# A change to a kernel

A Trainium2 kernel in raw Bass. Each change is traced through the code before it is run; then its result is given, and at the end why.

## The kernel

This version passes the check below. Parts that the changes do not touch are left out, as marked.

~~~python
import concourse.bass as bass
from concourse import mybir
from contextlib import ExitStack
FP32 = mybir.dt.float32
F32R = mybir.dt.float32r
U8 = mybir.dt.uint8
ALU = mybir.AluOpType
ACT = mybir.ActivationFunctionType
P = 128
EPS = 1e-5
MASKED = 1e30
def build_gnn_layer(nc, x, adj, ln1_g, ln1_b, ln2_g, ln2_b, wq, bq, wk, bk, wv, bv, wo, bo,
                    w1, b1, w2, b2, out):
    G, S, H = x.shape
    HEADS = 8
    D = H // HEADS
    FF = w1.shape[1]
    KT = H // P
    HPT = P // D
    FT = FF // P
    PAIRS = G // 2
    T2 = 2 * S
    BG = 4
    TB = BG * S
    BLOCKS = G // BG
    SCALE = float(D) ** -0.5
    assert S == P and H == 2 * P and HPT == 4 and FT == 8
    ctx = ExitStack()
    with ctx:
        def sb(name, shape, dt=FP32):
            return ctx.enter_context(nc.sbuf_tensor(name, shape, dt))
        def sem(name):
# ... lines 33 to 49 stand in the diff
        qkv_bias = sb("qkv_bias", [P, 3, KT])
        mlp_bias = sb("mlp_bias", [P, FT])
        bv_wide = sb("bv_wide", [P, KT, P])
        bo_rows = sb("bo_rows", [P, H])
        b2_rows = sb("b2_rows", [P, H])
        out_bias = sb("out_bias", [P, H])
        ident = sb("ident", [P, P])
        minus_half = sb("minus_half", [P, BG])
        stats = sb("stats", [P, 2, 6])
        mv = sb("mv", [P, 2, 2])
        var_eps = sb("var_eps", [P, 2])
        rstd = sb("rstd", [P, 2])
# ... lines 62 to 92 stand in the diff
        o_ps = bank[7][:, 0:H].rearrange("p (k q) -> p k q", k=KT)
        wo_ps = bank[7][:, H:2 * H]
        t2_ps = [bank[k] for k in range(KT)]
        h_ps = [bank[2], bank[3]]
        y_ps = [bank[4 + j][:, 0:H] for j in range(BG)]
        wait_taken = sem("wait_taken")
        x_in = sem("x_in")
        adj_in = sem("adj_in")
        qkv_in = sem("qkv_in")
        small_in = sem("small_in")
        rows_in = sem("rows_in")
        wo_in = sem("wo_in")
# ... lines 105 to 108 left out
        kz_zero = sem("kz_zero")
# ... lines 110 to 112 left out
        mlp_lo = sem("mlp_lo")
        bias_mm = sem("bias_mm")
        bias_done = sem("bias_done")
# ... lines 116 to 123 left out
        mask_done = sem("mask_done")
        xb_done = sem("xb_done")
        t_done = sem("t_done")
# ... lines 127 to 137 stand in the diff
        e_done = sem("e_done")
# ... lines 139 to 148 stand in the diff
        mv2_done = sem("mv2_done")
        var2_done = sem("var2_done")
        rstd2_done = sem("rstd2_done")
        nx2_done = sem("nx2_done")
        xb2_done = sem("xb2_done")
        t2_mm = sem("t2_mm")
        n2_hi_done = sem("n2_hi_done")
        n2_lo_done = sem("n2_lo_done")
        w1_mm = sem("w1_mm")
        gelu_done = sem("gelu_done")
        h_hi_done = sem("h_hi_done")
        h_lo_done = sem("h_lo_done")
        w2_mm = sem("w2_mm")
        y_out = sem("y_out")
        def wait(eng, s, value):
            if not isinstance(value, int) or value > 0:
                eng.wait_ge(s, value)
        def apart(dve):
            dve.sem_inc(wait_taken, 1)
        block = ctx.enter_context(nc.Block())
        @block.sync
        def _(sp):
            x_pairs = x.rearrange("g p c -> p g c")
            out_blocks = out.rearrange("g p c -> p g c")
# ... lines 173 to 186 stand in the diff
                    .then_inc(out_done, 16)
            sp.wait_ge(out_done, 16 * BLOCKS)
        @block.gpsimd
        def _(pool):
# ... lines 191 to 195 left out
            nc.gpsimd.memset(minus_half[:, :], -0.5).then_inc(consts, 1)
            pool.wait_ge(consts, 2)
            for n, row in enumerate((bo, b2)):
                dst = (bo_rows, b2_rows)[n]
                nc.gpsimd.dma_start(dst[:, :], row.partition_broadcast(P)).then_inc(rows_in, 16)
            def inv_std(i):
                wait(pool, var_done, i + 1)
                wait(pool, nx_done, i)
                nc.gpsimd.tensor_tensor(rstd[:, :], var_eps[:, :], minus_half[:, 0:2], ALU.pow)\
                    .then_inc(rstd_done, 1)
            def normalise(g):
                for k in range(KT):
                    wait(pool, rinv_done, 2 * g + k + 1)
                    wait(pool, pt_mm, 2 * g)
                    hs = slice(HPT * k, HPT * k + HPT)
                    nc.gpsimd.tensor_tensor(p_sb[:, hs, :], e_sb[:, hs, :],
                                            rinv[:, hs].unsqueeze(2).to_broadcast([P, HPT, S]),
                                            ALU.mult).then_inc(p_done, 1)
            def add_out_bias(i):
                wait(pool, nx_done, i + 1)
# ... lines 216 to 227 stand in the diff
            pool.wait_ge(bo_done, 1)
            add_out_bias(0)
            pair(0, 2)
            with nc.gpsimd.Fori(1, PAIRS - 2) as i:
# ... lines 232 to 247 stand in the diff
                add_mlp_bias(t)
        @block.scalar
        def _(act):
            for n, w in enumerate((wq, wk, wv)):
                act.dma_start(qkv_raw[:, n, :, :], w.rearrange("(k p) n -> p k n", p=P))\
# ... lines 253 to 260 left out
            for n in range(3):
                for k in range(KT):
                    nc.scalar.activation(wqkv_hi[:, n, k, :], qkv_raw[:, n, k, :], ACT.Copy,
# ... lines 264 to 286 stand in the diff
                nc.scalar.activation(v_sb[:, :, :], v_ps, ACT.Copy).then_inc(v_out, 1)
            def exps(g, heads):
                for h in heads:
                    wait(act, z_done, HEADS * g + h + 1)
                    if h == 0:
                        wait(act, p_done, 2 * g)
# ... lines 293 to 320 stand in the diff
                                     scale=ln_cols[:, 2, k:k + 1]).then_inc(mlp_hi, 1)
            nc.scalar.activation(w2_hi[:, :, :], w2_raw, ACT.Copy).then_inc(mlp_hi, 1)
            pair(0, True, False)
# ... lines 324 to 350 stand in the diff
                    nc.vector.bn_stats(stats[:, j, :], xs[:, 2 * i + j, :]).then_inc(stats_done, 1)
                for j in range(2):
                    wait(dve, stats_done, 2 * i + j + 1)
                    apart(dve)
                    nc.vector.bn_aggr(mv[:, j, :], stats[:, j, :]).then_inc(mv_done, 1)
                wait(dve, mv_done, 2 * i + 2)
                wait(dve, rstd_done, i)
                nc.vector.tensor_scalar(var_eps[:, :], mv[:, :, 1], EPS, None, ALU.add)\
                    .then_inc(var_done, 1)
            def pair_norm(i):
                wait(dve, rstd_done, i + 1)
                wait(dve, t_done, i)
                for j in range(2):
# ... lines 364 to 373 stand in the diff
                    if h % HPT == 0:
                        wait(dve, s_mm, 2 * g + h // HPT + 1)
                        apart(dve)
                    nc.vector.tensor_tensor_reduce(
                        out=z_neg[:, h, :], in0=s_ps[h // HPT][:, h % HPT, :], in1=mask_add[:, j, :],
                        scale=-SCALE, scalar=3e38, op0=ALU.add, op1=ALU.min,
                        accum_out=min_z[:, h:h + 1]).then_inc(z_done, 1)
            def reciprocals(g, k):
# ... lines 382 to 413 stand in the diff
            dve.wait_ge(qkv_in, 48)
            dve.wait_ge(small_in, 128)
            for n in range(3):
                for k in range(KT):
                    dve.wait_ge(w_hi, n * KT + k + 1)
                    nc.vector.scalar_tensor_tensor(
                        out=wqkv_lo[:, n, k, :], in0=qkv_raw[:, n, k, :], scalar=ln_cols[:, 0, k:k + 1],
                        in1=wqkv_hi[:, n, k, :].bitcast(FP32), op0=ALU.mult, op1=ALU.subtract).then_inc(w_lo, 1)
            dve.wait_ge(bias_mm, 1)
            bias_ps = bank[7]
            nc.vector.tensor_tensor(qkv_bias[:, :, :], bias_ps[:, 0:3 * KT].rearrange("p (n k) -> p n k", n=3),
                                    bias_cols[:, :, :], ALU.add).then_inc(bias_done, 1)
            lower_half(0)
            dve.wait_ge(bias_done, 1)
            for k in range(KT):
# ... lines 429 to 440 stand in the diff
            dve.wait_ge(mlp_in, 32)
            for k in range(KT):
                dve.wait_ge(mlp_hi, k + 1)
                nc.vector.scalar_tensor_tensor(
                    out=w1_lo[:, k, :], in0=w1_raw[:, k, :], scalar=ln_cols[:, 2, k:k + 1],
                    in1=w1_hi[:, k, :].bitcast(FP32), op0=ALU.mult, op1=ALU.subtract).then_inc(mlp_lo, 1)
            dve.wait_ge(mlp_hi, KT + 1)
            nc.vector.tensor_tensor(w2_lo[:, :, :], w2_raw, w2_hi[:, :, :].bitcast(FP32), ALU.subtract)\
                .then_inc(mlp_lo, 1)
# ... lines 450 to 490 stand in the diff
                for j in range(BG):
                    wait(dve, stats2_done, BG * t + j + 1)
                    apart(dve)
                    nc.vector.bn_aggr(mv2[:, j, :], stats2[:, j, :]).then_inc(mv2_done, 1)
                wait(dve, mv2_done, BG * t + BG)
                nc.vector.tensor_scalar(var_eps2[:, :], mv2[:, :, 1], EPS, None, ALU.add)\
                    .then_inc(var2_done, 1)
            def block_norm(t):
                wait(dve, rstd2_done, t + 1)
                wait(dve, t2_mm, KT * t)
                for j in range(BG):
# ... lines 502 to 512 stand in the diff
                wait(dve, w2_mm, FT * t + f - 1)
                nc.vector.tensor_copy(h_hi[:, u, :], h_sb[:, u, :]).then_inc(h_hi_done, 1)
                wait(dve, h_hi_done, FT * t + f + 1)
                nc.vector.tensor_tensor(h_lo[:, u, :], h_sb[:, u, :], h_hi[:, u, :].bitcast(FP32),
                                        ALU.subtract).then_inc(h_lo_done, 1)
            def outputs(t):
                wait(dve, w2_mm, FT * t + FT)
                wait(dve, xb2_done, t + 1)
# ... lines 521 to 546 stand in the diff
            def split_product(dst, hi, lo, rhs_hi, rhs_lo, ks):
                terms = [(a, b, k) for a, b in ((hi, rhs_hi), (hi, rhs_lo), (lo, rhs_hi)) for k in ks]
                for n, (a, b, k) in enumerate(terms):
                    mm = nc.tensor.matmul(dst, a(k), b(k), start=(n == 0), stop=(n == len(terms) - 1))
# ... lines 551 to 577 stand in the diff
                    toks = slice(j * S, (j + 1) * S)
                    mm = split_product(v_ps[:, j, :], lambda k: nt_hi[:, k, toks],
                                       lambda k: nt_lo[:, k, toks], lambda k: wqkv_hi[:, 2, k, :],
                                       lambda k: wqkv_lo[:, 2, k, :], range(KT))
# ... lines 582 to 637 stand in the diff
            pe.wait_ge(qkv_in, 48)
            pe.wait_ge(small_in, 128)
            bias_ps = bank[7]
            for n in range(3):
                for m in range(KT):
                    for k in range(KT):
                        mm = nc.tensor.matmul(bias_ps[:, n * KT + m:n * KT + m + 1],
                                              qkv_raw[:, n, k, m * P:(m + 1) * P], ln_cols[:, 1, k:k + 1],
                                              start=(k == 0), stop=(k == KT - 1))
# ... lines 647 to 653 stand in the diff
                mm = nc.tensor.matmul(wo_ps, bv_wide[:, k, :], wo_sb[:, k, :], start=(k == 0), stop=(k == KT - 1))
            mm.then_inc(bo_mm, 1)
            pe.wait_ge(mlp_in, 32)
            pe.wait_ge(bo_done, 1)
            for f in range(FT):
                for k in range(KT):
# ... lines 660 to 673 stand in the diff
                for k in range(KT):
                    for j in range(BG):
# ... lines 676 to 712 stand in the diff
    from concourse import mybir
# ... lines 714 to 738 left out
~~~

## The check

Each version is built for the chip and then run in the instruction-level simulator with its race detector on. The run must end, and the outputs must be finite and agree with the reference within bounds. A version can fail by a data race, a semaphore race, a deadlock, NaN or inf, wrong values, a read of memory that it has not written, or a refusal by the build. The simulator fills memory that was never written with NaN and refuses most reads of bytes that still belong to an earlier tile.

## Change 1, to the kernel above

~~~diff
--- before.py
+++ after.py
@@ -33,17 +33,21 @@
             return ctx.enter_context(nc.semaphore(name))
         xs = sb("xs", [P, G, H])
         adj_u8 = sb("adj_u8", [P, G, S], U8)
-        qkv_raw = sb("qkv_raw", [P, 3, KT, H])
+        first_f32 = sb("first_f32", [P, 3 * KT * H])
+        qkv_raw = first_f32[:, :].rearrange("p (n k c) -> p n k c", n=3, k=KT)
         wqkv_hi = sb("wqkv_hi", [P, 3, KT, H], F32R)
         wqkv_lo = sb("wqkv_lo", [P, 3, KT, H], F32R)
         wo_sb = sb("wo_sb", [P, KT, H])
-        mlp_f32 = sb("mlp_f32", [P, 2, FT * H])
+        wo_hi = sb("wo_hi", [P, KT, H], F32R)
+        wo_lo = sb("wo_lo", [P, KT, H], F32R)
         w1_hi = sb("w1_hi", [P, KT, FF], F32R)
         w1_lo = sb("w1_lo", [P, KT, FF], F32R)
         w2_hi = sb("w2_hi", [P, FT, H], F32R)
         w2_lo = sb("w2_lo", [P, FT, H], F32R)
-        w1_raw = mlp_f32[:, 0, :].rearrange("p (k n) -> p k n", k=KT)
-        w2_raw = mlp_f32[:, 1, :].rearrange("p (f n) -> p f n", f=FT)
+        GW = FF * KT // H
+        LATE = (G - 2 * GW) // 2
+        w1_raw = xs[:, G - 2 * GW:G - GW, :].rearrange("p (k g) c -> p k (g c)", k=KT)
+        w2_raw = xs[:, G - GW:G, :]
         ln_cols = sb("ln_cols", [P, 4, KT])
         bias_cols = sb("bias_cols", [P, 3, KT])
         b1_cols = sb("b1_cols", [P, FT])
@@ -62,31 +66,39 @@
         nx = sb("nx", [P, 2, H])
         nt_hi = sb("nt_hi", [P, KT, T2], F32R)
         nt_lo = sb("nt_lo", [P, KT, T2], F32R)
-        qT = sb("qT", [P, KT, T2])
-        kz = sb("kz", [P, KT, HPT, T2])
+        q_hi = sb("q_hi", [P, KT, T2], F32R)
+        q_lo = sb("q_lo", [P, KT, T2], F32R)
+        k_halves = sb("k_halves", [P, 2, KT, T2], F32R)
+        kz_all = sb("kz_all", [P, 2 * KT * HPT * T2], F32R)
+        kz = kz_all[:, :].rearrange("p (u k j t) -> p u k j t", u=2, k=KT, j=HPT)
         v_sb = sb("v_sb", [P, 2, H])
         mask_add = sb("mask_add", [P, 2, S])
-        z_neg = sb("z_neg", [P, HEADS, S])
+        z_all = sb("z_all", [P, HEADS * S])
+        z_neg = z_all[:, :].rearrange("p (h k) -> p h k", h=HEADS)
         min_z = sb("min_z", [P, HEADS])
         e_sb = sb("e_sb", [P, HEADS, S])
         sums = sb("sums", [P, HEADS])
         rinv = sb("rinv", [P, HEADS])
         p_sb = sb("p_sb", [P, HEADS, S])
         pT = sb("pT", [P, HEADS, S])
-        oT = sb("oT", [P, KT, S])
+        oT_hi = sb("oT_hi", [P, KT, S], F32R)
+        oT_lo = sb("oT_lo", [P, KT, S], F32R)
         stats2 = sb("stats2", [P, BG, 6])
         mv2 = sb("mv2", [P, BG, 2])
         var_eps2 = sb("var_eps2", [P, BG])
         rstd2 = sb("rstd2", [P, BG])
-        nx2 = mlp_f32[:, 0, 0:BG * H].rearrange("p (g c) -> p g c", g=BG)
-        h_sb = mlp_f32[:, 1, 0:2 * TB].rearrange("p (u t) -> p u t", u=2)
-        n2_hi = sb("n2_hi", [P, KT, TB], F32R)
-        n2_lo = sb("n2_lo", [P, KT, TB], F32R)
-        h_hi = sb("h_hi", [P, 2, TB], F32R)
-        h_lo = sb("h_lo", [P, 2, TB], F32R)
+        nx2 = first_f32[:, 0:BG * H].rearrange("p (g c) -> p g c", g=BG)
+        h_sb = z_all[:, :].rearrange("p (u t) -> p u t", u=2)
+        n2_even = sb("n2_even", [P, 2, KT, TB], F32R)
+        part = 2 * KT * TB
+        n2_odd = kz_all[:, 0:part].rearrange("p (u k t) -> p u k t", u=2, k=KT)
+        h_hi = kz_all[:, part:part + 2 * TB].rearrange("p (u t) -> p u t", u=2)
+        h_lo = kz_all[:, part + 2 * TB:part + 4 * TB].rearrange("p (u t) -> p u t", u=2)
+        n2_hi = [n2_even[:, 0, :, :], n2_odd[:, 0, :, :]]
+        n2_lo = [n2_even[:, 1, :, :], n2_odd[:, 1, :, :]]
         bank = [ctx.enter_context(nc.psum_tensor(f"bank{n}", [P, 512], FP32)) for n in range(8)]
-        tq_ps = bank[0][:, :].rearrange("p (k t) -> p k t", k=KT)
-        k_ps = bank[1][:, :].rearrange("p (k t) -> p k t", k=KT)
+        q_ps = bank[0][:, :].rearrange("p (k t) -> p k t", k=KT)
+        tk_ps = bank[1][:, :].rearrange("p (k t) -> p k t", k=KT)
         v_ps = bank[2][:, :].rearrange("p (g c) -> p g c", g=2)
         s_ps = [bank[3 + k][:, :].rearrange("p (h k) -> p h k", h=HPT) for k in range(KT)]
         pt_ps = [bank[5 + k][:, :].rearrange("p (h q) -> p h q", h=HPT) for k in range(KT)]
@@ -127,11 +139,16 @@
         hi_done = sem("hi_done")
         lo_done = sem("lo_done")
         k_mm = sem("k_mm")
+        q0_mm = sem("q0_mm")
         q_mm = sem("q_mm")
         v_mm = sem("v_mm")
-        k_act = sem("k_act")
-        k_dve = sem("k_dve")
-        q_out = sem("q_out")
+        k_hi_done = sem("k_hi_done")
+        k_lo_done = sem("k_lo_done")
+        kz_in = sem("kz_in")
+        q_hi_done = sem("q_hi_done")
+        q_lo_done = sem("q_lo_done")
+        wo_hi_done = sem("wo_hi_done")
+        wo_lo_done = sem("wo_lo_done")
         v_out = sem("v_out")
         s_mm = sem("s_mm")
         z_done = sem("z_done")
@@ -139,10 +156,12 @@
         rinv_done = sem("rinv_done")
         p_done = sem("p_done")
         pt_mm = sem("pt_mm")
-        pt_act = sem("pt_act")
-        pt_dve = sem("pt_dve")
+        pt_first = sem("pt_first")
+        pt_even = sem("pt_even")
+        pt_odd = sem("pt_odd")
         pv_mm = sem("pv_mm")
-        o_out = sem("o_out")
+        o_hi_done = sem("o_hi_done")
+        o_lo_done = sem("o_lo_done")
         wo_mm = sem("wo_mm")
         x1_done = sem("x1_done")
         stats2_done = sem("stats2_done")
@@ -173,14 +192,34 @@
             def load_pair(i):
                 wait(sp, x_in, 16 * i)
                 sp.dma_start(xs[:, bass.ts(i, 2), :], x_pairs[:, bass.ts(i, 2), :]).then_inc(x_in, 16)
+            def spread_keys(i):
+                wait(sp, k_hi_done, KT * i + KT)
+                wait(sp, k_lo_done, KT * i + KT)
+                wait(sp, s_mm, 4 * i)
+                wait(sp, kz_in, 16 * HPT * i)
+                for j in range(HPT):
+                    q = slice(D * j, D * j + D)
+                    sp.dma_start(kz[q, :, :, j, :].rearrange("p u k t -> p (u k) t").bitcast(FP32),
+                                 k_halves[q, :, :, :].rearrange("p u k t -> p (u k) t").bitcast(FP32)).then_inc(kz_in, 16)
             load_pair(0)
             sp.dma_start(adj_u8[:, :, :], adj).then_inc(adj_in, 16)
             load_pair(1)
             sp.dma_start(wo_sb[:, :, :], wo.rearrange("(k p) n -> p k n", p=P)).then_inc(wo_in, 16)
             sp.dma_start(w1_raw, w1.rearrange("(k p) n -> p k n", p=P)).then_inc(mlp_in, 16)
             sp.dma_start(w2_raw, w2.rearrange("(f p) n -> p f n", p=P)).then_inc(mlp_in, 16)
-            with nc.sync.Fori(2, PAIRS) as i:
+            load_pair(2)
+            sp.wait_ge(kz_zero, 1)
+            spread_keys(0)
+            with nc.sync.Fori(3, LATE) as i:
                 load_pair(i)
+                spread_keys(i - 2)
+            sp.wait_ge(mlp_lo, KT + 1)
+            sp.wait_ge(bias_mm, 2)
+            with nc.sync.Fori(LATE, PAIRS) as i:
+                load_pair(i)
+                spread_keys(i - 2)
+            spread_keys(PAIRS - 2)
+            spread_keys(PAIRS - 1)
             with nc.sync.Fori(0, BLOCKS) as t:
                 sp.wait_ge(y_out, BG * t + BG)
                 sp.dma_start(out_blocks[:, bass.ts(t, BG), :], xs[:, bass.ts(t, BG), :])\
@@ -216,12 +255,18 @@
                 nc.gpsimd.tensor_tensor(xs[:, bass.ts(i, 2), :], xs[:, bass.ts(i, 2), :],
                                         out_bias[:, :].unsqueeze(1).to_broadcast([P, 2, H]),
                                         ALU.add).then_inc(xb_done, 1)
+            def inv_std2(t):
+                wait(pool, var2_done, t + 1)
+                nc.gpsimd.tensor_tensor(rstd2[:, :], var_eps2[:, :], minus_half[:, :], ALU.pow)\
+                    .then_inc(rstd2_done, 1)
             def pair(i, ahead):
                 normalise(2 * i)
+                if ahead >= 1:
+                    add_out_bias(i + 1)
                 if ahead >= 2:
                     inv_std(i + 2)
-                if ahead >= 1:
-                    add_out_bias(i + 1)
+                if ahead == 0:
+                    inv_std2(0)
                 normalise(2 * i + 1)
             inv_std(0)
             inv_std(1)
@@ -232,16 +277,11 @@
                 pair(i, 2)
             pair(PAIRS - 2, 1)
             pair(PAIRS - 1, 0)
-            def inv_std2(t):
-                wait(pool, var2_done, t + 1)
-                nc.gpsimd.tensor_tensor(rstd2[:, :], var_eps2[:, :], minus_half[:, :], ALU.pow)\
-                    .then_inc(rstd2_done, 1)
             def add_mlp_bias(t):
                 wait(pool, nx2_done, t + 1)
                 nc.gpsimd.tensor_tensor(xs[:, bass.ts(t, BG), :], xs[:, bass.ts(t, BG), :],
                                         b2_rows[:, :].unsqueeze(1).to_broadcast([P, BG, H]),
                                         ALU.add).then_inc(xb2_done, 1)
-            inv_std2(0)
             add_mlp_bias(0)
             with nc.gpsimd.Fori(1, BLOCKS) as t:
                 inv_std2(t)
@@ -264,23 +304,27 @@
                                          scale=ln_cols[:, 0, k:k + 1]).then_inc(w_hi, 1)
             def upper_half(i):
                 wait(act, t_done, i + 1)
-                wait(act, v_mm, i)
-                nc.scalar.activation(nt_hi[:, :, :], tq_ps, ACT.Copy).then_inc(hi_done, 1)
-            def key_blocks(i):
+                wait(act, q_mm, i)
+                nc.scalar.activation(nt_hi[:, :, :], tk_ps, ACT.Copy).then_inc(hi_done, 1)
+            def keys_hi(i):
                 wait(act, k_mm, i + 1)
+                wait(act, kz_in, 16 * HPT * i)
+                for k in range(KT):
+                    nc.scalar.activation(k_halves[:, 0, k, :], tk_ps[:, k, :], ACT.Identity,
+                                         bias=qkv_bias[:, 1, k:k + 1]).then_inc(k_hi_done, 1)
+            def queries_hi(i, k):
+                wait(act, q0_mm if k == 0 else q_mm, i + 1)
                 wait(act, s_mm, 4 * i)
-                wait(act, kz_zero, 1)
-                for j in range(HPT // 2):
-                    q = slice(D * j, D * j + D)
-                    for k in range(KT):
-                        last = nc.scalar.activation(kz[q, k, j, :], k_ps[q, k, :], ACT.Identity,
-                                                    bias=qkv_bias[q, 1, k:k + 1])
-                        last.then_inc(k_act, 1)
-            def queries(i):
-                wait(act, q_mm, i + 1)
-                for k in range(KT):
-                    nc.scalar.activation(qT[:, k, :], tq_ps[:, k, :], ACT.Identity,
-                                         bias=qkv_bias[:, 0, k:k + 1]).then_inc(q_out, 1)
+                nc.scalar.activation(q_hi[:, k, :], q_ps[:, k, :], ACT.Identity,
+                                     bias=qkv_bias[:, 0, k:k + 1]).then_inc(q_hi_done, 1)
+            def masks(i):
+                wait(act, z_done, 2 * HEADS * i)
+                nc.scalar.activation(mask_add[:, :, :], adj_u8[:, bass.ts(i, 2), :], ACT.Copy,
+                                     scale=MASKED, bias=-MASKED).then_inc(mask_done, 1)
+            def heads_hi(g):
+                wait(act, pv_mm, g + 1)
+                wait(act, wo_mm, g)
+                nc.scalar.activation(oT_hi[:, :, :], o_ps, ACT.Copy).then_inc(o_hi_done, 1)
             def values(i):
                 wait(act, v_mm, i + 1)
                 wait(act, pv_mm, 2 * i)
@@ -293,28 +337,47 @@
                     nc.scalar.activation(e_sb[:, h, :], z_neg[:, h, :], ACT.Exp,
                                          bias=min_z[:, h:h + 1], scale=-1.0,
                                          accum_out=sums[:, h:h + 1]).then_inc(e_done, 1)
-            def weights_out(g):
-                wait(act, pt_mm, 2 * g + 1)
+            def weights_out(g, k, out_sem):
+                wait(act, pt_mm, 2 * g + k + 1)
                 wait(act, pv_mm, g)
-                nc.scalar.activation(pT[:, 0:HPT, :], pt_ps[0], ACT.Copy).then_inc(pt_act, 1)
+                nc.scalar.activation(pT[:, HPT * k:HPT * k + HPT, :], pt_ps[k], ACT.Copy).then_inc(out_sem, 1)
             def pair(i, first, last):
+                if not last:
+                    upper_half(i + 1)
                 exps(2 * i, range(HPT))
                 if not first:
-                    weights_out(2 * i - 1)
+                    weights_out(2 * i - 1, 0, pt_first)
                 exps(2 * i, range(HPT, HEADS))
+                if not first:
+                    heads_hi(2 * i - 1)
+                if not last:
+                    keys_hi(i + 1)
                 values(i)
+                exps(2 * i + 1, range(HEADS))
                 if not last:
-                    upper_half(i + 1)
-                exps(2 * i + 1, range(HPT))
-                weights_out(2 * i)
-                exps(2 * i + 1, range(HPT, HEADS))
+                    masks(i + 1)
+                weights_out(2 * i, 0, pt_first)
+                weights_out(2 * i, 1, pt_even)
                 if not last:
-                    key_blocks(i + 1)
-                    queries(i + 1)
+                    queries_hi(i + 1, 0)
+                heads_hi(2 * i)
+                if not last:
+                    queries_hi(i + 1, 1)
+            def upper_half2(t, par):
+                for k in range(KT):
+                    wait(act, t2_mm, KT * t + k + 1)
+                    wait(act, w1_mm, FT * (t - 1))
+                    nc.scalar.activation(n2_hi[par][:, k, :], t2_ps[k][:, :], ACT.Copy)\
+                        .then_inc(n2_hi_done, 1)
             upper_half(0)
             act.wait_ge(bias_done, 1)
-            key_blocks(0)
-            queries(0)
+            keys_hi(0)
+            queries_hi(0, 0)
+            queries_hi(0, 1)
+            act.wait_ge(adj_in, 16)
+            masks(0)
+            act.wait_ge(wo_in, 16)
+            nc.scalar.activation(wo_hi[:, :, :], wo_sb[:, :, :], ACT.Copy).then_inc(wo_hi_done, 1)
             act.wait_ge(mlp_in, 32)
             for k in range(KT):
                 nc.scalar.activation(w1_hi[:, k, :], w1_raw[:, k, :], ACT.Copy,
@@ -324,27 +387,27 @@
             with nc.scalar.Fori(1, PAIRS - 1) as i:
                 pair(i, False, False)
             pair(PAIRS - 1, False, True)
-            weights_out(G - 1)
-            def upper_half2(t):
-                for k in range(KT):
-                    wait(act, t2_mm, KT * t + k + 1)
-                    wait(act, w1_mm, FT * t)
-                    nc.scalar.activation(n2_hi[:, k, :], t2_ps[k][:, :], ACT.Copy)\
-                        .then_inc(n2_hi_done, 1)
-            def gelus(t):
+            upper_half2(0, 0)
+            weights_out(G - 1, 0, pt_first)
+            heads_hi(G - 1)
+            def gelu(t, f):
+                wait(act, w1_mm, FT * t + f + 1)
+                wait(act, h_lo_done, FT * t + f - 1)
+                nc.scalar.activation(h_sb[:, f % 2, :], h_ps[f % 2][:, :], ACT.Gelu,
+                                     bias=mlp_bias[:, f:f + 1]).then_inc(gelu_done, 1)
+            def mlp_block(t, par, last):
                 for f in range(FT):
-                    wait(act, w1_mm, FT * t + f + 1)
-                    wait(act, h_lo_done, FT * t + f - 1)
-                    nc.scalar.activation(h_sb[:, f % 2, :], h_ps[f % 2][:, :], ACT.Gelu,
-                                         bias=mlp_bias[:, f:f + 1]).then_inc(gelu_done, 1)
-            upper_half2(0)
-            gelus(0)
-            with nc.scalar.Fori(1, BLOCKS) as t:
-                upper_half2(t)
-                gelus(t)
+                    gelu(t, f)
+                    if f == 4 and not last:
+                        upper_half2(t + 1, 1 - par)
+            mlp_block(0, 0, False)
+            with nc.scalar.Fori(0, (BLOCKS - 2) // 2) as u:
+                mlp_block(2 * u + 1, 1, False)
+                mlp_block(2 * u + 2, 0, False)
+            mlp_block(BLOCKS - 1, 1, True)
         @block.vector
         def _(dve):
-            nc.vector.memset(kz[:, :, :, :], 0.0).then_inc(kz_zero, 1)
+            nc.vector.memset(kz_all[:, :].bitcast(FP32), 0.0).then_inc(kz_zero, 1)
             def pair_stats(i):
                 wait(dve, x_in, 16 * i + 16)
                 for j in range(2):
@@ -364,10 +427,6 @@
                     last = nc.vector.tensor_scalar(nx[:, j, :], xs[:, 2 * i + j, :], mv[:, j, 0:1],
                                                    rstd[:, j:j + 1], ALU.subtract, ALU.mult)
                 last.then_inc(nx_done, 1)
-            def masks(i):
-                wait(dve, z_done, 2 * HEADS * i)
-                nc.vector.tensor_scalar(mask_add[:, :, :], adj_u8[:, bass.ts(i, 2), :],
-                                        MASKED, MASKED, ALU.mult, ALU.subtract).then_inc(mask_done, 1)
             def scores(g, j):
                 wait(dve, e_done, HEADS * g)
                 for h in range(HEADS):
@@ -382,32 +441,39 @@
                 wait(dve, e_done, HEADS * g + HPT * (k + 1))
                 hs = slice(HPT * k, HPT * k + HPT)
                 nc.vector.reciprocal(rinv[:, hs], sums[:, hs]).then_inc(rinv_done, 1)
-            def weights_out(g):
+            def weights_out(i):
+                g = 2 * i + 1
                 wait(dve, pt_mm, 2 * g + 2)
                 wait(dve, pv_mm, g)
-                nc.vector.tensor_copy(pT[:, HPT:HEADS, :], pt_ps[1]).then_inc(pt_dve, 1)
-            def heads_out(g):
-                wait(dve, pv_mm, g + 1)
+                nc.vector.tensor_copy(pT[:, HPT:HEADS, :], pt_ps[1]).then_inc(pt_odd, 1)
+            def heads_lo(g):
+                wait(dve, o_hi_done, g + 1)
                 wait(dve, wo_mm, g)
-                nc.vector.tensor_copy(oT[:, :, :], o_ps).then_inc(o_out, 1)
+                nc.vector.tensor_tensor(oT_lo[:, :, :], o_ps, oT_hi[:, :, :].bitcast(FP32),
+                                        ALU.subtract).then_inc(o_lo_done, 1)
             def residual(i, g):
                 wait(dve, wo_mm, g + 1)
                 wait(dve, xb_done, i + 1)
                 nc.vector.tensor_tensor(xs[:, g, :], wo_ps, xs[:, g, :], ALU.add).then_inc(x1_done, 1)
             def lower_half(i):
                 wait(dve, hi_done, i + 1)
-                wait(dve, v_mm, i)
-                nc.vector.tensor_tensor(nt_lo[:, :, :], tq_ps, nt_hi[:, :, :].bitcast(FP32), ALU.subtract)\
+                wait(dve, q_mm, i)
+                nc.vector.tensor_tensor(nt_lo[:, :, :], tk_ps, nt_hi[:, :, :].bitcast(FP32), ALU.subtract)\
                     .then_inc(lo_done, 1)
-            def key_blocks(i):
-                wait(dve, k_mm, i + 1)
+            def keys_lo(i):
+                wait(dve, kz_in, 16 * HPT * i)
+                for k in range(KT):
+                    wait(dve, k_hi_done, KT * i + k + 1)
+                    nc.vector.scalar_tensor_tensor(
+                        out=k_halves[:, 1, k, :], in0=tk_ps[:, k, :], scalar=qkv_bias[:, 1, k:k + 1],
+                        in1=k_halves[:, 0, k, :].bitcast(FP32), op0=ALU.add, op1=ALU.subtract)\
+                        .then_inc(k_lo_done, 1)
+            def queries_lo(i, k):
+                wait(dve, q_hi_done, KT * i + k + 1)
                 wait(dve, s_mm, 4 * i)
-                for j in range(HPT // 2, HPT):
-                    q = slice(D * j, D * j + D)
-                    for k in range(KT):
-                        nc.vector.tensor_scalar(kz[q, k, j, :], k_ps[q, k, :],
-                                                qkv_bias[q, 1, k:k + 1], None, ALU.add)\
-                            .then_inc(k_dve, 1)
+                nc.vector.scalar_tensor_tensor(
+                    out=q_lo[:, k, :], in0=q_ps[:, k, :], scalar=qkv_bias[:, 0, k:k + 1],
+                    in1=q_hi[:, k, :].bitcast(FP32), op0=ALU.add, op1=ALU.subtract).then_inc(q_lo_done, 1)
             dve.wait_ge(consts, 2)
             pair_stats(0)
             pair_norm(0)
@@ -429,12 +495,14 @@
                 last = nc.vector.tensor_scalar(bv_wide[:, k, :], ident[:, :], 0.0, qkv_bias[:, 2, k:k + 1],
                                                ALU.mult, ALU.add)
             last.then_inc(bv_done, 1)
-            dve.wait_ge(kz_zero, 1)
-            key_blocks(0)
+            keys_lo(0)
             pair_stats(1)
             pair_norm(1)
-            dve.wait_ge(adj_in, 16)
-            masks(0)
+            queries_lo(0, 0)
+            queries_lo(0, 1)
+            dve.wait_ge(wo_hi_done, 1)
+            nc.vector.tensor_tensor(wo_lo[:, :, :], wo_sb[:, :, :], wo_hi[:, :, :].bitcast(FP32), ALU.subtract)\
+                .then_inc(wo_lo_done, 1)
             dve.wait_ge(rows_in, 32)
             dve.wait_ge(bo_mm, 1)
             nc.vector.tensor_tensor(out_bias[:, :], wo_ps, bo_rows[:, :], ALU.add).then_inc(bo_done, 1)
@@ -450,41 +518,6 @@
             dve.wait_ge(bias_mm, 2)
             nc.vector.tensor_tensor(mlp_bias[:, :], bias_ps[:, 3 * KT:3 * KT + FT], b1_cols[:, :], ALU.add)\
                 .then_inc(bias_done, 1)
-            def pair(i, first, ahead):
-                wait(dve, mask_done, i + 1)
-                scores(2 * i, 0)
-                if not first:
-                    weights_out(2 * i - 1)
-                reciprocals(2 * i, 0)
-                if ahead >= 2:
-                    pair_stats(i + 2)
-                if not first:
-                    heads_out(2 * i - 1)
-                reciprocals(2 * i, 1)
-                if ahead >= 1:
-                    lower_half(i + 1)
-                if not first:
-                    residual(i - 1, 2 * i - 1)
-                scores(2 * i + 1, 1)
-                if ahead >= 1:
-                    masks(i + 1)
-                weights_out(2 * i)
-                reciprocals(2 * i + 1, 0)
-                if ahead >= 2:
-                    pair_norm(i + 2)
-                heads_out(2 * i)
-                reciprocals(2 * i + 1, 1)
-                if ahead >= 1:
-                    key_blocks(i + 1)
-                residual(i, 2 * i)
-            pair(0, True, 2)
-            with nc.vector.Fori(1, PAIRS - 2) as i:
-                pair(i, False, 2)
-            pair(PAIRS - 2, False, 1)
-            pair(PAIRS - 1, False, 0)
-            weights_out(G - 1)
-            heads_out(G - 1)
-            residual(PAIRS - 1, G - 1)
             def block_stats(t):
                 for j in range(BG):
                     nc.vector.bn_stats(stats2[:, j, :], xs[:, BG * t + j, :]).then_inc(stats2_done, 1)
@@ -502,11 +535,12 @@
                     last = nc.vector.tensor_scalar(nx2[:, j, :], xs[:, BG * t + j, :], mv2[:, j, 0:1],
                                                    rstd2[:, j:j + 1], ALU.subtract, ALU.mult)
                 last.then_inc(nx2_done, 1)
-            def lower_half2(t):
+            def lower_half2(t, par):
                 for k in range(KT):
                     wait(dve, n2_hi_done, KT * t + k + 1)
-                    nc.vector.tensor_tensor(n2_lo[:, k, :], t2_ps[k][:, :], n2_hi[:, k, :].bitcast(FP32),
-                                            ALU.subtract).then_inc(n2_lo_done, 1)
+                    nc.vector.tensor_tensor(n2_lo[par][:, k, :], t2_ps[k][:, :],
+                                            n2_hi[par][:, k, :].bitcast(FP32), ALU.subtract)\
+                        .then_inc(n2_lo_done, 1)
             def halves(t, f):
                 u = f % 2
                 wait(dve, gelu_done, FT * t + f + 1)
@@ -521,26 +555,63 @@
                 for j in range(BG):
                     nc.vector.tensor_tensor(xs[:, BG * t + j, :], y_ps[j], xs[:, BG * t + j, :], ALU.add)\
                         .then_inc(y_out, 1)
-            def mlp_block(t, first, last):
-                if not first:
-                    outputs(t - 1)
+            def mlp_block(t, par, first, last):
                 for f in range(FT):
                     halves(t, f)
-                    if f == 0 and not last:
+                    if f == 0 and not first:
+                        outputs(t - 1)
+                    if f == 1 and not last:
                         block_stats(t + 1)
                     if f == 2 and not last:
                         block_norm(t + 1)
-                if not last:
-                    lower_half2(t + 1)
-            dve.wait_ge(mlp_lo, KT + 1)
-            dve.wait_ge(x1_done, G)
-            block_stats(0)
-            block_norm(0)
-            lower_half2(0)
-            mlp_block(0, True, False)
-            with nc.vector.Fori(1, BLOCKS - 1) as t:
-                mlp_block(t, False, False)
-            mlp_block(BLOCKS - 1, False, True)
+                    if f == 4 and not last:
+                        lower_half2(t + 1, 1 - par)
+            def pair(i, first, ahead):
+                if ahead >= 1:
+                    lower_half(i + 1)
+                wait(dve, mask_done, i + 1)
+                scores(2 * i, 0)
+                if not first:
+                    weights_out(i - 1)
+                reciprocals(2 * i, 0)
+                if not first:
+                    heads_lo(2 * i - 1)
+                reciprocals(2 * i, 1)
+                if ahead >= 1:
+                    keys_lo(i + 1)
+                if ahead == 0:
+                    block_stats(0)
+                scores(2 * i + 1, 1)
+                if not first:
+                    residual(i - 1, 2 * i - 1)
+                if ahead >= 2:
+                    pair_stats(i + 2)
+                if ahead == 0:
+                    block_norm(0)
+                reciprocals(2 * i + 1, 0)
+                reciprocals(2 * i + 1, 1)
+                if ahead >= 2:
+                    pair_norm(i + 2)
+                if ahead >= 1:
+                    queries_lo(i + 1, 0)
+                heads_lo(2 * i)
+                if ahead >= 1:
+                    queries_lo(i + 1, 1)
+                residual(i, 2 * i)
+            pair(0, True, 2)
+            with nc.vector.Fori(1, PAIRS - 2) as i:
+                pair(i, False, 2)
+            pair(PAIRS - 2, False, 1)
+            pair(PAIRS - 1, False, 0)
+            lower_half2(0, 0)
+            weights_out(PAIRS - 1)
+            heads_lo(G - 1)
+            residual(PAIRS - 1, G - 1)
+            mlp_block(0, 0, True, False)
+            with nc.vector.Fori(0, (BLOCKS - 2) // 2) as u:
+                mlp_block(2 * u + 1, 1, False, False)
+                mlp_block(2 * u + 2, 0, False, False)
+            mlp_block(BLOCKS - 1, 1, False, True)
             outputs(BLOCKS - 1)
         @block.tensor
         def _(pe):
@@ -551,27 +622,26 @@
                 return mm
             def transposed(i):
                 wait(pe, nx_done, i + 1)
-                wait(pe, q_out, KT * i)
+                wait(pe, k_lo_done, KT * i)
                 for j in range(2):
                     for k in range(KT):
-                        mm = nc.tensor.transpose(tq_ps[:, k, j * S:(j + 1) * S],
+                        mm = nc.tensor.transpose(tk_ps[:, k, j * S:(j + 1) * S],
                                                  nx[:, j, k * P:(k + 1) * P], ident[:, :])
                 mm.then_inc(t_done, 1)
-            def project(n, dst):
-                for m in range(KT):
-                    cols = slice(m * P, (m + 1) * P)
-                    mm = split_product(dst[:, m, :], lambda k: wqkv_hi[:, n, k, cols],
-                                       lambda k: wqkv_lo[:, n, k, cols],
-                                       lambda k: nt_hi[:, k, :], lambda k: nt_lo[:, k, :], range(KT))
-                return mm
+            def project(n, dst, m):
+                cols = slice(m * P, (m + 1) * P)
+                return split_product(dst[:, m, :], lambda k: wqkv_hi[:, n, k, cols],
+                                     lambda k: wqkv_lo[:, n, k, cols],
+                                     lambda k: nt_hi[:, k, :], lambda k: nt_lo[:, k, :], range(KT))
             def keys(i):
                 wait(pe, hi_done, i + 1)
                 wait(pe, lo_done, i + 1)
-                wait(pe, k_act, HPT * i)
-                wait(pe, k_dve, HPT * i)
-                project(1, k_ps).then_inc(k_mm, 1)
-            def queries(i):
-                project(0, tq_ps).then_inc(q_mm, 1)
+                project(1, tk_ps, 0)
+                project(1, tk_ps, 1).then_inc(k_mm, 1)
+            def queries(i, m):
+                if m == 0:
+                    wait(pe, q_lo_done, KT * i)
+                project(0, q_ps, m).then_inc(q0_mm if m == 0 else q_mm, 1)
             def values(i):
                 wait(pe, v_out, i)
                 for j in range(2):
@@ -582,56 +652,63 @@
                 mm.then_inc(v_mm, 1)
             def scores(g, j):
                 wait(pe, z_done, HEADS * g)
-                for k in range(KT):
-                    nc.tensor.matmul(s_ps[k], qT[:, k, j * S:(j + 1) * S],
-                                     kz[:, k, :, j * S:(j + 1) * S], start=True, stop=True)\
+                toks = slice(j * S, (j + 1) * S)
+                for k in range(KT):
+                    split_product(s_ps[k], lambda k: q_hi[:, k, toks], lambda k: q_lo[:, k, toks],
+                                  lambda k: kz[:, 0, k, :, toks], lambda k: kz[:, 1, k, :, toks], [k])\
                         .then_inc(s_mm, 1)
-            def weights_transposed(g):
+            def weights_transposed(i, g, j):
                 for k in range(KT):
                     wait(pe, p_done, 2 * g + k + 1)
                     if k == 0:
-                        wait(pe, pt_act, g)
+                        wait(pe, pt_first, g)
+                    elif j == 0:
+                        wait(pe, pt_odd, i)
                     else:
-                        wait(pe, pt_dve, g)
+                        wait(pe, pt_even, i + 1)
                     for h in range(HPT):
                         mm = nc.tensor.transpose(pt_ps[k][:, h, :], p_sb[:, HPT * k + h, :], ident[:, :])
                     mm.then_inc(pt_mm, 1)
             def weighted_values(i, g, j):
                 wait(pe, v_out, i + 1)
-                wait(pe, pt_act, g + 1)
-                wait(pe, pt_dve, g + 1)
+                wait(pe, pt_first, g + 1)
+                wait(pe, pt_even if j == 0 else pt_odd, i + 1)
                 wait(pe, x1_done, g)
                 for h in range(HEADS):
                     mm = nc.tensor.matmul(o_ps[D * (h % HPT):D * (h % HPT) + D, h // HPT, :],
                                           v_sb[:, j, D * h:D * h + D], pT[:, h, :], start=True, stop=True)
                 mm.then_inc(pv_mm, 1)
             def out_projection(g):
-                wait(pe, o_out, g + 1)
-                for k in range(KT):
-                    mm = nc.tensor.matmul(wo_ps, oT[:, k, :], wo_sb[:, k, :], start=(k == 0),
-                                          stop=(k == KT - 1))
-                mm.then_inc(wo_mm, 1)
-            def pair(i, first, last):
-                wait(pe, k_act, HPT * i + HPT)
-                wait(pe, k_dve, HPT * i + HPT)
-                wait(pe, q_out, KT * i + KT)
+                wait(pe, o_hi_done, g + 1)
+                wait(pe, o_lo_done, g + 1)
+                split_product(wo_ps, lambda k: oT_hi[:, k, :], lambda k: oT_lo[:, k, :],
+                              lambda k: wo_hi[:, k, :], lambda k: wo_lo[:, k, :], range(KT)).then_inc(wo_mm, 1)
+            def pair(i, first, ahead):
+                wait(pe, q_hi_done, KT * i + KT)
+                wait(pe, q_lo_done, KT * i + KT)
+                wait(pe, kz_in, 16 * HPT * i + 16 * HPT)
                 scores(2 * i, 0)
                 if not first:
-                    weights_transposed(2 * i - 1)
-                values(i)
+                    weights_transposed(i - 1, 2 * i - 1, 1)
+                if ahead >= 1:
+                    keys(i + 1)
                 if not first:
                     weighted_values(i - 1, 2 * i - 1, 1)
-                if not last:
-                    transposed(i + 1)
+                scores(2 * i + 1, 1)
                 if not first:
                     out_projection(2 * i - 1)
-                scores(2 * i + 1, 1)
-                weights_transposed(2 * i)
-                if not last:
-                    keys(i + 1)
+                if ahead >= 1:
+                    values(i + 1)
+                if ahead == 0:
+                    transposed2(0)
+                weights_transposed(i, 2 * i, 0)
+                if ahead >= 1:
+                    queries(i + 1, 0)
                 weighted_values(i, 2 * i, 0)
-                if not last:
-                    queries(i + 1)
+                if ahead >= 1:
+                    queries(i + 1, 1)
+                if ahead >= 2:
+                    transposed(i + 2)
                 out_projection(2 * i)
             pe.wait_ge(consts, 2)
             transposed(0)
@@ -647,7 +724,10 @@
             mm.then_inc(bias_mm, 1)
             pe.wait_ge(w_lo, 3 * KT)
             keys(0)
-            queries(0)
+            values(0)
+            queries(0, 0)
+            queries(0, 1)
+            transposed(1)
             pe.wait_ge(wo_in, 16)
             pe.wait_ge(bv_done, 1)
             for k in range(KT):
@@ -660,14 +740,6 @@
                     mm = nc.tensor.matmul(bias_ps[:, 3 * KT + f:3 * KT + f + 1], w1_raw[:, k, f * P:(f + 1) * P],
                                           ln_cols[:, 3, k:k + 1], start=(k == 0), stop=(k == KT - 1))
             mm.then_inc(bias_mm, 1)
-            pe.wait_ge(bias_done, 2)
-            pair(0, True, False)
-            with nc.tensor.Fori(1, PAIRS - 1) as i:
-                pair(i, False, False)
-            pair(PAIRS - 1, False, True)
-            weights_transposed(G - 1)
-            weighted_values(PAIRS - 1, G - 1, 1)
-            out_projection(G - 1)
             def transposed2(t):
                 wait(pe, nx2_done, t + 1)
                 wait(pe, n2_lo_done, KT * t)
@@ -676,37 +748,53 @@
                         mm = nc.tensor.transpose(t2_ps[k][:, j * S:(j + 1) * S],
                                                  nx2[:, j, k * P:(k + 1) * P], ident[:, :])
                     mm.then_inc(t2_mm, 1)
-            def up(t, f):
+            def up(t, par, f):
+                if f == 0:
+                    wait(pe, n2_lo_done, KT * t + KT)
                 wait(pe, gelu_done, FT * t + f - 1)
                 cols = slice(f * P, (f + 1) * P)
                 split_product(h_ps[f % 2][:, :], lambda k: w1_hi[:, k, cols], lambda k: w1_lo[:, k, cols],
-                              lambda k: n2_hi[:, k, :], lambda k: n2_lo[:, k, :], range(KT)).then_inc(w1_mm, 1)
+                              lambda k: n2_hi[par][:, k, :], lambda k: n2_lo[par][:, k, :], range(KT))\
+                    .then_inc(w1_mm, 1)
             def down(t, f):
                 wait(pe, h_lo_done, FT * t + f + 1)
-                if f == 0:
-                    wait(pe, y_out, BG * t)
                 u = f % 2
                 for j in range(BG):
+                    if f == 0:
+                        wait(pe, y_out, BG * (t - 1) + j + 1)
                     toks = slice(j * S, (j + 1) * S)
                     for n, (a, b) in enumerate(((h_hi, w2_hi), (h_hi, w2_lo), (h_lo, w2_hi))):
                         mm = nc.tensor.matmul(y_ps[j], a[:, u, toks], b[:, f, :],
                                               start=(f == 0 and n == 0), stop=(f == FT - 1 and n == 2))
                 mm.then_inc(w2_mm, 1)
-            def mlp_block(t, last):
-                wait(pe, n2_lo_done, KT * t + KT)
+            def mlp_block(t, par, last):
                 for f in range(FT):
-                    up(t, f)
-                    if f >= 1:
+                    if f > 0:
+                        up(t, par, f)
                         down(t, f - 1)
-                    if f == FT - 2 and not last:
+                    if f == 4 and not last:
                         transposed2(t + 1)
+                if not last:
+                    up(t + 1, 1 - par, 0)
                 down(t, FT - 1)
+            pe.wait_ge(bias_done, 2)
+            pe.wait_ge(wo_lo_done, 1)
+            pair(0, True, 2)
+            with nc.tensor.Fori(1, PAIRS - 2) as i:
+                pair(i, False, 2)
+            pair(PAIRS - 2, False, 1)
+            pair(PAIRS - 1, False, 0)
+            weights_transposed(PAIRS - 1, G - 1, 1)
+            pe.wait_ge(z_done, HEADS * G)
+            up(0, 0, 0)
+            weighted_values(PAIRS - 1, G - 1, 1)
+            out_projection(G - 1)
             pe.wait_ge(x1_done, G)
-            transposed2(0)
-            mlp_block(0, False)
-            with nc.tensor.Fori(1, BLOCKS - 1) as t:
-                mlp_block(t, False)
-            mlp_block(BLOCKS - 1, True)
+            mlp_block(0, 0, False)
+            with nc.tensor.Fori(0, (BLOCKS - 2) // 2) as u:
+                mlp_block(2 * u + 1, 1, False)
+                mlp_block(2 * u + 2, 0, False)
+            mlp_block(BLOCKS - 1, 1, True)
 def kernel(**inputs):
     import numpy as np
     import concourse.bacc as bacc
~~~

### Trace

1. Hunks in order.
- SBUF, weights: `qkv_raw` becomes a view of `first_f32`; new F32R `wo_hi`, `wo_lo`; `w1_raw`, `w2_raw` move into the last `2*GW` graphs of `xs`.
- SBUF, attention: F32R `q_hi`, `q_lo`, `k_halves`, `kz_all`, `oT_hi`, `oT_lo`, `n2_even`; `h_sb` aliases `z_all`; `nx2` aliases `first_f32`; `n2_odd`, `h_hi`, `h_lo` alias `kz_all`; bank 0 is `q_ps`, bank 1 is `tk_ps`.
- Semaphores: new `q0_mm`, `k_hi_done`, `k_lo_done`, `kz_in`, `q_*_done`, `wo_*_done`, `pt_first/even/odd`, `o_*_done`.
- SP: `spread_keys` DMAs, loads split at `LATE`.
- Pool: `add_out_bias` precedes `inv_std`; `inv_std2(0)` enters the last pair.
- ACT, DVE, PE: hi/lo splits, `masks` moves to ACT, pairs reordered, MLP pipelined by parity.

2. Shapes. S=128, H=256, KT=2, FF=1024, D=32, TB=512, GW=8. G is not printed; G=32 (PAIRS=16, LATE=8, BLOCKS=8) serves as the example. `kz_all` has 4096 columns; `part`=2048, `h_hi` takes 2048:3072, `h_lo` 3072:4096. `h_sb` is 2×512 = 1024 = `z_all`. `nx2` takes 1024 of 1536. All views fit. The space total cannot be formed without G.

3. `kz_in`. `spread_keys(i)` issues four DMAs of 16 after `wait(sp, kz_in, 64*i)`. Every consumer waits on a multiple of 64, the full count of all DMAs issued so far, so no partial count meets a wait. `s_mm >= 4*i` frees `kz`; `sp.wait_ge(kz_zero, 1)` orders the memset first. `keys_hi(i)` and `keys_lo(i)` wait `kz_in >= 64*i` before overwriting `k_halves`.

4. Weights inside `xs`. Pairs 8 to 15 load after `mlp_lo >= 3` and `bias_mm >= 2`. `mlp_lo` follows `mlp_hi`, which covers the ACT reads; `bias_mm` 2 covers the PE reads. The first loop loads pairs 3 to 7 only. SP order is `load_pair(i)` then `spread_keys(i-2)`; keys of pair i-2 need only pairs already loaded, so no cycle forms.

5. Bank 1. `transposed(i)` waits `k_lo_done >= 2i`; `keys(i)` waits `hi_done` and `lo_done`; `lower_half` follows `hi_done`. Is ACT `keys_hi` k=1 reading bank 1 while DVE `keys_lo` k=0 reads it? `keys_lo` waits only `k_hi_done >= 2i+k+1`; for i=0, k=0 that is 1, while ACT's second activation reads `tk_ps[:, 1, :]`. The Trainium skill, "PSUM — Partial Sum Buffer", states that two engines on one bank and quadrant collide, read against read included, even at disjoint columns. No line orders these two reads.

6. Bank 0. PE prologue: `queries(0, 0)` increments `q0_mm` to 1, then `queries(0, 1)` issues six matmuls into `q_ps[:, 1, :]`, columns 256:512 of bank 0, with no wait (`if m == 0` guards the only one). ACT `queries_hi(0, 0)` waits `q0_mm >= 1`, `s_mm >= 0` is skipped, and reads `q_ps[:, 0, :]`, columns 0:256 of bank 0, all 128 partitions. Does anything order this ACT read against those PE writes? ACT's earlier waits (`bias_done`, `k_mm`) precede both on PE. PE waits on `q_hi_done` only in `pair`, later. ACT is released exactly as PE begins m=1, unless still busy with `keys_hi(0)`, which `values(0)` gives time to finish. This is a TensorE write against a ScalarE read of one bank, unordered on every schedule. DVE `queries_lo(0, 0)` adds a third unordered access. In a middle trip, i=5, `weighted_values(5, 10, 0)` separates the halves, but it waits on `v_out`, `pt_first`, `pt_even`, `x1_done`, none of which follows `queries_hi(6, 0)`: ACT issues that right after `weights_out(10, 1, pt_even)`. The pair stays unordered in every trip.

7. Bank 7. `heads_hi(g)` reads `o_ps`, columns 0:256, on ACT; `heads_lo` follows by `o_hi_done`; `out_projection` waits for both; `weighted_values` waits `x1_done >= g`. `residual(g-1)` therefore ends before `pv_mm` reaches g+1. This bank is serialised.

8. `nt_hi`, `nt_lo`. `upper_half(i+1)` waits `q_mm >= i+1`. PE issues `values(i)` before `queries(i, 1)`, and the same page states matmuls start and complete in program order, so the removed `v_mm` wait is covered. `values(1)` waits `v_out >= 1`; ACT `values(0)` in pair 0 waits `v_mm >= 1`, met in the prologue.

9. `v_sb`. ACT `values(i)` waits `pv_mm >= 2i`, produced by `weighted_values(i-1, 2i-1, 1)` in PE pair i. That follows `keys(i+1)`, needing `upper_half(i+1)` and `lower_half(i+1)`, first in their pairs. `t_done >= i+2` comes from `transposed(i+1)` in PE pair i-1. The chain advances.

10. `pT`. Even g: ACT copies both halves; `pt_even` reaches i+1. Odd g: DVE `weights_out(i-1)` waits `pt_mm >= 4i`. `weights_transposed(i, 2i, 0)` k=1 waits `pt_odd >= i`, given in DVE pair i. Counts agree for i=0, 5 and the tail call with PAIRS-1.

11. Masks. ACT `masks(i+1)` waits `z_done >= 16(i+1)`, after DVE `scores(2i+1)`; DVE waits `mask_done >= i+1`. The value is 1e30·adj − 1e30 as before. The Trainium skill does not say whether Copy takes an immediate bias with uint8 input; no finding rests on it.

12. Pool. `inv_std(i+2)` waits `var_done >= i+3`, which DVE now gives after `scores(2i+1)` and `residual(2i-1)`; these need `normalise(2i-1)`, already done. `normalise(2i+1)` follows, and `pair_norm(i+2)` needs `rstd_done` from Pool. `pair_stats(i+2)` overwrites `mv` after `pair_norm(i+1)` under its `stats_done` waits, whose increments sit on later DVE `bn_stats`; `pair_norm(i+2)` overwrites `nx` under `t_done >= i+2`. No cycle appears.

13. Transition. `transposed2(0)` writes banks 0 and 1 in the last pair. Bank 0's readers are covered by the `q_*_done` waits; bank 1's by `kz_in`, which follows `k_lo_done`. `up(0, 0, 0)` writes bank 2; the printed order has `weighted_values(15, 30, 0)` waiting `v_out >= 16` earlier. `gelu(0, 0)` writes `z_all` after all exps on ACT. `halves(0, 0)` writes `kz_all` after `gelu_done`, which follows `w1_mm` and so the last score matmuls.

14. MLP. `upper_half2(t+1)` at f=4 waits `t2_mm`, issued after `up(t,4)`, `down(t,3)`; `down(t,3)` needs `h_lo_done >= 8t+4`, from gelu 3. `w1_mm >= 8t` frees the other parity. `down(t,0)` writes bank 4+j after `y_out >= 4(t-1)+j+1`; DVE gives `halves(t,0)` before `outputs(t-1)`. These waits are satisfiable.

15. Weighing. No deadlock, semaphore race or wrong index turned up. The DMA through an FP32 bitcast into F32R tensors and the unformed space total leave a refusal possible, but no printed line shows one. Unordered same-bank pairs stand, among them the read-read on bank 1 in step 5, met first, and the write-read on bank 0 in step 6, present on every schedule from the prologue onward. The forecast is a PSUM bank conflict reported as a data race.

Verdict before the run: it fails with a data race (chance of passing: 27 in 100).

### Result

The version failed with a data race.

~~~text
PsumBankConflict: PSUM bank conflict (core 0): DVE READ(bank1) and the earlier Activation READ(bank1) both use PSUM bank 1, partitions 0-31, and nothing orders them: the earlier instruction is Activation instruction #20 and engine DVE is only synchronized with Activation instructions through #19.
Prior Instruction I-357 : ACT Activation out=[dt.float32r@k_halves_set+256:[[1024, 128], [1, 256]]] in=[dt.float32@bank1_set+256:[[512, 128], [1, 256]], dt.float32@qkv_bias_set+3:[[6, 128], [1, 1]], 1, 0] func=ActivationFunctionType.Identity  update:S[k_hi_done]++1
Current Instruction I-849 : DVE TensorScalarPtr wait:S[k_hi_done]>=1 out=[dt.float32r@k_halves_set+512:[[1024, 128], [1, 256]]] in=[dt.float32@bank1_set:[[512, 128], [1, 256]], dt.float32@qkv_bias_set+2:[[6, 128], [1, 1]], dt.float32@k_halves_set:[[1024, 128], [1, 256]]] op0=AluOpType.add reverse0=False op1=AluOpType.subtract reverse1=False apply_transpose=False is_tensor_scalar_addr=False is_scalar_tensor_tensor=True is_tensor_tensor_scan=False negate_second_output=False  update:S[k_lo_done]++1
~~~

## Trying a fix

Step 5 found this fault: Activation #20, I-357, reads bank 1 from +256, while I-849 on DVE waits only for `k_hi_done` >= 1. The read needs both key increments. Step 6 names the same slip on bank 0, mended here too: `queries(i, 1)` must wait for `queries_lo(i, 0)`.

~~~diff
--- before.py
+++ after.py
@@ -464,5 +464,5 @@
                 wait(dve, kz_in, 16 * HPT * i)
                 for k in range(KT):
-                    wait(dve, k_hi_done, KT * i + k + 1)
+                    wait(dve, k_hi_done, KT * i + KT)
                     nc.vector.scalar_tensor_tensor(
                         out=k_halves[:, 1, k, :], in0=tk_ps[:, k, :], scalar=qkv_bias[:, 1, k:k + 1],
@@ -640,6 +640,5 @@
                 project(1, tk_ps, 1).then_inc(k_mm, 1)
             def queries(i, m):
-                if m == 0:
-                    wait(pe, q_lo_done, KT * i)
+                wait(pe, q_lo_done, KT * i + m)
                 project(0, q_ps, m).then_inc(q0_mm if m == 0 else q_mm, 1)
             def values(i):
~~~

DVE now reads bank 1 after both ACT key reads. On bank 0, `q_lo_done` >= 2i + 1 follows the ACT and DVE reads of half 0, and `q_mm` then releases half 1. DVE issues `queries_lo(i + 1, 0)` before `heads_lo(2 * i)`, and ACT issues its half before `heads_hi`, so no cycle forms. No space is added. A second fault that the first one hid, in left-out lines or in the tail, is the main risk. Chance of passing: 83 in 100.

The patched version passed the check.

The pass confirms that the patched order satisfies the check; the patched version was not run on a chip. Both waits cure the bank sharing rather than hide it. They give up overlap inside each bank: DVE's first key half against ACT's second, and PE's second query half against the readers of the first. Neither hunk was tested alone, so the run does not prove that the bank 0 wait was needed; that rests on step 6.

## Why change 1 failed

The deciding rule is in the Trainium skill, "PSUM — Partial Sum Buffer": two engines on one bank and quadrant collide, read against read and at disjoint columns. By that page, an overlap on a chip raises `PSUM_COLLISION` and readers mostly get wrong data (not run). Before the change, ACT and DVE `key_blocks` read bank 1 on different quadrants, partitions 0 to 63 and 64 to 127, and `q_mm` was given after both query halves.

The trace in hindsight. The forecast before the first run was right. Step 5 decided it, and step 15 ranked that pair first. The bank 0 fault of step 6 holds in the code, though no run reported it; the patched version orders it with `q_lo_done >= KT * i + m`. The pair and graph numbers in steps 2, 4 and 13 come from the example G=32, which is not printed. The run reaching the simulator settles the build doubts: space, the FP32-bitcast DMA, and Copy with immediate bias on uint8 were all accepted.

To carry over. When a hi/lo split has ACT and DVE read slices of one PSUM tile with a semaphore step per slice, check whether the next slice, read or written by the other engine or PE, lies in the same bank and quadrant. A per-slice wait orders the slice, not the bank.
